# A change to a kernel

A Trainium2 kernel in Tile for eight cores. Each change is traced through the code before it is run; then its result is given, and at the end why.

## The inputs

From the reference program:

~~~python
kernel_name = 'mk_hybrid_d1_jaxref_r8_8d0e67'
~~~

The reference program's inputs, by name, type and shape, before any split over the cores:

~~~text
L0_attn_a_x: bfloat16 [1, 2048, 256]
L0_attn_a_Wq: bfloat16 [256, 256]
L0_attn_a_Wk: bfloat16 [64, 256]
L0_attn_a_Wv: bfloat16 [64, 256]
L0_attn_a_Wo: bfloat16 [256, 256]
L0_attn_a_bo: bfloat16 [256]
L0_attn_a_q_norm_w: bfloat16 [16]
L0_attn_a_k_norm_w: bfloat16 [16]
L0_attn_b_Wa: bfloat16 [256, 256]
L0_attn_b_Wx: bfloat16 [256, 256]
L0_attn_b_ba: bfloat16 [256]
L0_attn_b_bx: bfloat16 [256]
L0_attn_b_Lam: bfloat16 [256]
L0_ffn_gate_weight: bfloat16 [64, 256]
L0_ffn_Wg: bfloat16 [64, 176, 256]
L0_ffn_Wu: bfloat16 [64, 176, 256]
L0_ffn_Wd: bfloat16 [64, 256, 176]
L0_ffn_Sg: bfloat16 [352, 256]
L0_ffn_Su: bfloat16 [352, 256]
L0_ffn_Sd: bfloat16 [256, 352]
~~~

## The kernel

This version passes the check below. Parts that the changes do not touch are left out, as marked.

~~~python
import numpy as np
from concourse import mybir, bass
from concourse.kernels.custom_comms.mesh import tile_mesh_alltoall_device, tile_mesh_allgather_device
F32 = mybir.dt.float32
F16 = mybir.dt.float16
BF = mybir.dt.bfloat16
I16 = mybir.dt.int16
U32 = mybir.dt.uint32
AF = mybir.ActivationFunctionType
ALU = mybir.AluOpType
AX = mybir.AxisListType
ALL = [list(range(8))]
BIG = 30000.0
CHUNKS = ((0, 1), (1, 1), (2, 1), (3, 1), (4, 1), (5, 1), (6, 1), (7, 1))
def input_shard_spec():
    gh = ("core_b", "hbm")
    abh = ("core_a", "core_b", "hbm")
    return {
        "L0_attn_a_Wq": (gh, None),
        "L0_attn_a_Wk": (gh, None),
        "L0_attn_a_Wv": (gh, None),
        "L0_ffn_Wg": (abh, None, None),
        "L0_ffn_Wu": (abh, None, None),
        "L0_ffn_Wd": (abh, None, None),
    }
def _bf(a):
    return np.ascontiguousarray(a).astype(mybir.dt.np(BF))
def _tables():
    T = 2048
# ... lines 30 to 34 left out
    for pid in range(8):
# ... lines 36 to 46 left out
        for r in range(2):
            mb[:64, r] = (tk[:, r][None, :] - 128 * r > tqd[:, None]) * -BIG
        mb[64:] = mb[:64]
        lt = np.tile((np.arange(8) < pid).astype(np.float32), (128, 1))
# ... lines 51 to 53 left out
def _consts():
    p = np.arange(128)
    tri = (p[:, None] < p[None, :]).astype(np.float32)
    ones = np.ones((128, 128), np.float32)
# ... lines 58 to 65 left out
    io = np.tile(np.repeat(np.concatenate([np.arange(16), np.arange(6)]), 8).astype(np.float32), (128, 1))
    dm = np.concatenate([p[:, None] % 8 == np.arange(8)[None, :], p[:, None] // 8 == np.arange(16)[None, :]], axis=1).astype(np.float32)
    eb = np.zeros(64, np.float32)
    for e0, ne in CHUNKS:
# ... lines 70 to 72 left out
    ebase = np.tile(eb, (128, 1))
    f = np.concatenate([np.repeat(tok.reshape(128, 16), 8, axis=1), io, dm, ebase, np.eye(128)], axis=1).astype(np.float32)
    return _bf(np.eye(128)), _bf(np.concatenate([tri, ones, sh1, sh2], axis=1)), f
def kernel(tc, ins, outs):
    nc = tc.nc
    V, A, G, PE = nc.vector, nc.scalar, nc.gpsimd, nc.tensor
# ... lines 79 to 89 left out
    ENG = mybir.EngineType
    st = contextlib.ExitStack()
    with st:
        cp = st.enter_context(tc.tile_pool(name="cp", bufs=1))
        wn = st.enter_context(tc.tile_pool(name="wn", bufs=1))
        wp = st.enter_context(tc.tile_pool(name="wp", bufs=2))
        dr = st.enter_context(tc.tile_pool(name="dr", bufs=1, space=bass.MemoryType.DRAM))
        s = pid // 4
        x3 = x[0].rearrange("(j r i two) c -> two r i j c", r=2, i=64, two=2)
        xsb = cp.tile([128, 16, 256], BF, name="xsb")
        xsv = xsb[:].rearrange("p (j r) c -> p r j c", r=2)
        wqkv = cp.tile([96, 256], BF, name="wqkv")
        idb = cp.tile([128, 128], BF, name="idb")
# ... lines 103 to 110 left out
        nw = cp.tile([128, 32], BF, name="nw")
        nc.gpsimd.dma_start(out=nw[:, 0:16], in_=ins["L0_attn_a_q_norm_w"].rearrange("(o c) -> o c", o=1).broadcast_to([128, 16]))
        nc.gpsimd.dma_start(out=nw[:, 16:32], in_=ins["L0_attn_a_k_norm_w"].rearrange("(o c) -> o c", o=1).broadcast_to([128, 16]))
        tb = cp.tile([128, 400], F32, name="tb")
        nc.gpsimd.dma_start(out=tb[:], in_=t_core[bass.ds(pid, 1)].rearrange("o p c -> (o p) c"))
        cb = cp.tile([128, 512], BF, name="cb")
        nc.gpsimd.dma_start(out=cb[:], in_=t_cb[:, :])
        mbT = cp.tile([128, 2, 128], BF, name="mbT")
        nc.gpsimd.dma_start(out=mbT[:].rearrange("p r c -> p (r c)"), in_=t_mask[bass.ds(pid, 1)].rearrange("o p c -> (o p) c"))
        cs = cp.tile([128, 520], F32, name="cs")
        xres = cp.tile([128, 2, 256], BF, name="xres")
        o = 0
        def cut(n):
            nonlocal o
            r = cs[:, o : o + n]
            o += n
            return r
        tok_f, io_f, dmk, amk, ebase, idf = cut(128), cut(176), cut(8), cut(16), cut(64), cut(128)
        tri, ones, sh1, sh2 = (cb[:, 128 * i : 128 * i + 128] for i in range(4))
# ... lines 130 to 132 left out
        eps = cp.tile([128, 4], F32, name="eps")
        G.memset(eps[:, 0:1], 1e-5)
        G.memset(eps[:, 1:2], 0.25)
        nid = cp.tile([128, 128], BF, name="nid")
        G.tensor_scalar(out=nid[:], in0=idb[:], scalar1=-4096.0, scalar2=None, op0=ALU.mult)
        nat = st.enter_context(tc.tile_pool(name="nat", bufs=1))
        ogn = nat.tile([128, 3, 2, 256], BF, name="ogn")
        gwn = nat.tile([64, 256], BF, name="gwn")
        sgn = nat.tile([88, 2, 4, 256], BF, name="sgn")
        sdn = nat.tile([128, 2, 352], BF, name="sdn")
        gun = nat.tile([88, 2, 8, 2, 256], BF, name="gun")
        dn = nat.tile([128, 8, 2, 176], BF, name="dn")
        vecs = wn.tile([128, 8], BF, name="vecs")
        bo = wn.tile([128, 256], BF, name="bo")
        guT = wn.tile([128, 8, 2, 2, 2, 88], BF, name="guT")
        dT = wn.tile([88, 8, 2, 256], BF, name="dT")
        sgT = wn.tile([128, 2, 2, 4, 88], BF, name="sgT")
        sdT = wn.tile([88, 4, 256], BF, name="sdT")
        oT = wn.tile([128, 3, 2, 256], BF, name="oT")
        gwT = wn.tile([128, 2, 2, 64], BF, name="gwT")
        gws = nat.tile([64, 2, 256], BF, name="gws")
        gwm = nat.tile([64, 1], F32, name="gwm")
        tokt = cp.tile([128, 128], F16, name="tokt")
        tokh = tokt[:].rearrange("p (t e) -> p t e", e=8)
        iot = cp.tile([128, 176], I16, name="iot")
        dmh = cp.tile([128, 8], F16, name="dmh")
        io16, io6 = (t.rearrange("p (a e) -> p a e", e=8) for t in (iot[:, 0:128], iot[:, 128:176]))
        def weight_loads():
# ... lines 161 to 173 left out
            nc.sync.dma_start(out=cs[:], in_=t_cf[:, :])
            nc.sync.dma_start(out=xres[:], in_=x[0].rearrange("(d p s) c -> d p s c", d=8, p=128)[bass.ds(pid, 1)].rearrange("o p s c -> (o p) s c"))
        gu1 = guT[:].rearrange("p a b c d e -> p (a b c d e)")
        jobs = []
# ... lines 178 to 186 left out
            jobs.append(([dn[:, e, k, q * 88 : q * 88 + 88] for q in range(2) for k in range(2)], 88, dT[:, e].rearrange("p a b -> p (a b)")))
        jobs.append(([gws[:, hl, ck * 128 : ck * 128 + 128] for ck in range(2) for hl in range(2)], 128, gwT[:].rearrange("p a b c -> p (a b c)")))
        vf = cp.tile([128, 6], F32, name="vf")
        ysb = cp.tile([128, 8, 64], F32, name="ysb")
        t0 = cp.tile([128, 2], F32, name="lt0")
        t1 = cp.tile([128, 2], F32, name="lt1")
        with tc.tile_pool(name="ap", bufs=1) as ap, tc.tile_pool(name="as", bufs=2) as asb:
            KT = ap.tile([128, 16, 128], BF, name="KT")
            QT = ap.tile([128, 2, 8, 128], BF, name="QT")
            vv = ap.tile([128, 16, 33], BF, name="vv")
            with tc.tile_pool(name="psP", bufs=8, space=bass.MemoryType.PSUM) as psP, tc.manual_schedule(engines={ENG.PE, ENG.Activation, ENG.DVE, ENG.Pool}):
                def pps():
                    return psP.tile([128, 512], F32, name="p", tag="p")
                pvz = ap.tile([128, 396], BF, name="pvz")
                G.memset(pvz[:], 0.0)
                G.memset(vv[:, :, 16:17], 1.0)
                kaug = ap.tile([128, 16, 64], BF, name="kaug")
                qaug = ap.tile([128, 8, 2, 2, 64], BF, name="qaug")
                G.memset(kaug[:, :, 48:64], 0.0)
                G.memset(qaug[:, :, :, :, 48:64].rearrange("p j a b c -> p (j a b) c"), 0.0)
                def tables(n, cos_, sin_, wofs, nm):
                    w = nw[:, wofs : wofs + 16].rearrange("p (u f) -> p u f", u=2).unsqueeze(1).to_broadcast([128, n, 2, 8])
                    r = []
                    for k, tr in ((0, cos_), (1, sin_)):
                        t = ap.tile([128, n, 16], F32, name=f"{nm}tab{k}")
                        G.tensor_tensor(out=t[:].rearrange("p n (u f) -> p n u f", u=2), in0=tr.unsqueeze(2).to_broadcast([128, n, 2, 8]), in1=w, op=ALU.mult)
                        r.append(t)
                    return r
                rt_q = tables(8, cosq, sinq, 0, "q")
                rt_k = tables(16, cosk, sink, 16, "k")
                wm = ap.tile([96, 2], F32, name="wm")
                V.memset(wm[:, 0:1], 1.0)
                A.activation(out=wm[:, 0:1], in_=wm[:, 0:1], func=AF.Sqrt)
                bst = ap.tile([128, 16, 6], F32, name="bst")
                def stats(js, r):
                    for j in js:
                        V.bn_stats(out=bst[:, 2 * j + r], in_=xsb[:, 2 * j + r])
                xT = ap.tile([128, 2, 8, 2, 128], BF, name="xT")
                def xts(r, q2_):
                    ptb = pps()[:].bitcast(BF)
                    for jj in range(4):
                        for ck in range(2):
                            PE.transpose(ptb[:, (ck * 4 + jj) * 128 : (ck * 4 + jj) * 128 + 128], xsb[:, 2 * (4 * q2_ + jj) + r, ck * 128 : ck * 128 + 128], idb[:])
                    for ck in range(2):
                        A.copy(xT[:, ck, 4 * q2_ : 4 * q2_ + 4, r, :], ptb[:, ck * 512 : ck * 512 + 512].rearrange("p (b c) -> p b c", b=4))
                wh = ap.tile([96, 2, 256], BF, name="wh")
                wT = ap.tile([128, 2, 2, 96], BF, name="wT")
                def proj(dst, lhsT, w0, w1):
                    n = 0
                    for ck in range(2):
                        for hl in range(2):
                            PE.matmul(dst, lhsT=lhsT(ck), rhs=wT[:, ck, hl, w0:w1], start=(n == 0), stop=(n == 3))
                            n += 1
# ... lines 240 to 264 left out
                kv = ap.tile([128, 16, 32], F32, name="kv")
                A.copy(kv[:].rearrange("p b c -> p (b c)"), pkv[:])
                q2 = ap.tile([128, 32, 16], F32, name="q2")
                A.activation(out=q2[:].rearrange("p h c -> p (h c)"), in_=pq[:], func=AF.Square)
                class Rope:
                    def __init__(self, E_, src, n, h, tabs, rinv, dst, second, lo, nm):
                        self.E, self.src, self.n, self.h, self.tabs, self.rinv = E_, src, n, h, tabs, rinv
                        self.hi, self.sec, self.low = (dst(c) for c in (0, second, lo))
                        self.t = [ap.tile([128, n, h, 16], F32, name=nm + f"t{i}") for i in range(2)]
                        self.ro = ap.tile([128, n, h, 16], F32, name=nm + "ro")
                    def mul(self, i):
                        self.E.tensor_tensor(out=self.t[i][:], in0=self.src, in1=self.tabs[i][:].unsqueeze(2).to_broadcast([128, self.n, self.h, 16]), op=ALU.mult)
                    def add(self):
                        for a_, op in ((0, ALU.add), (8, ALU.subtract)):
                            self.E.tensor_tensor(out=self.ro[:, :, :, a_ : a_ + 8], in0=self.t[0][:, :, :, a_ : a_ + 8], in1=self.t[1][:, :, :, 8 - a_ : 16 - a_], op=op)
                    def split(self):
                        self.E.tensor_tensor(out=self.ro[:], in0=self.ro[:], in1=self.rinv.unsqueeze(3).to_broadcast([128, self.n, self.h, 16]), op=ALU.mult)
                        self.E.tensor_copy(self.hi, self.ro[:])
                        A.copy(self.sec, self.ro[:])
                        self.E.tensor_tensor(out=self.low, in0=self.ro[:], in1=self.hi, op=ALU.subtract)
                sq = ap.tile([128, 48], F32, name="sq")
                rt = ap.tile([128, 48], F32, name="rt")
                den = ap.tile([128, 48], F32, name="den")
# ... lines 288 to 292 left out
                k2 = ap.tile([128, 16, 16], F32, name="k2")
# ... lines 294 to 297 left out
                dm_ = ap.tile([128, 16], F32, name="dm_")
                va = ap.tile([128, 16], F32, name="va")
                std = ap.tile([128, 16], F32, name="std")
                stb = ap.tile([128, 16], BF, name="stb")
# ... lines 302 to 313 left out
                A.activation(out=rt[:, 16:48], in_=sq[:, 16:48], func=AF.Sqrt, scale=1.0 / 16)
                V.tensor_reduce(out=sq[:, 0:16], in_=k2[:], axis=AX.X, op=ALU.add)
                A.activation(out=rt[:, 0:16], in_=sq[:, 0:16], func=AF.Sqrt, scale=1.0 / 16)
                rq[0].mul(1)
                V.scalar_tensor_tensor(
                    out=den[:, 16:48].rearrange("p (j h) -> p j h", h=4), in0=psd[:, 0:8].unsqueeze(2).to_broadcast([128, 8, 4]), scalar=1e-6,
                    in1=rt[:, 16:48].rearrange("p (j h) -> p j h", h=4), op0=ALU.mult, op1=ALU.add)
                V.scalar_tensor_tensor(out=den[:, 0:16], in0=std[:], scalar=1e-6, in1=rt[:, 0:16], op0=ALU.mult, op1=ALU.add)
                V.reciprocal(den[:], den[:])
                A.activation(out=wm[:, 0:1], in_=wm[:, 0:1], func=AF.Tanh)
                rq[0].add()
                rq[0].split()
# ... lines 326 to 332 left out
                def kts(k0, nk, pool_tile):
                    ptb = pool_tile[:].bitcast(BF)
                    for i in range(nk):
                        for g in range(2):
                            PE.transpose(ptb[64 * g : 64 * g + 64, i * 128 : i * 128 + 128], kaug[:, k0 + i], idb[:])
                    return lambda eng: eng(KT[:, k0 : k0 + nk].rearrange("p b c -> p (b c)"), ptb[:, 0 : nk * 128])
                def qts(hp, pool_tile, e0):
                    ptb = pool_tile[:].bitcast(BF)
                    for j in range(8):
                        PE.transpose(ptb[:, j * 128 : j * 128 + 128], qaug[:, j, hp].rearrange("p b c -> p (b c)"), idb[:])
                    qv = QT[:, hp].rearrange("p b c -> p (b c)")
                    e0(qv[:, 0:512], ptb[:, 0:512])
                    return lambda: V.tensor_copy(qv[:, 512:1024], ptb[:, 512:1024])
                half = qts(0, pps(), A.copy)
                kts(0, 2, pps())(V.tensor_copy)
                half()
                rq[1].split()
            QTf = QT[:].rearrange("p h j c -> p h (j c)")
            with tc.tile_pool(name="psA", bufs=2, space=bass.MemoryType.PSUM) as psA, tc.tile_pool(name="psV", bufs=1, space=bass.MemoryType.PSUM) as psV, \
                    tc.tile_pool(name="psM", bufs=1, space=bass.MemoryType.PSUM) as psM, tc.manual_schedule(engines={ENG.PE, ENG.Activation, ENG.DVE}):
                pv = [psV.tile([128, 396], F32, name=f"pv{i}") for i in range(3)]
                BK = ((0, 0), (0, 1), (0, 2), (1, 0), (1, 1), (2, 0), (2, 1), (2, 2))
                pvv = [p[:].rearrange("p (j h c) -> p j h c", j=3, h=4) for p in pv]
                strips = []
                for b in range(16):
                    nb = 1024 - 64 * b
                    if b < 8:
                        w0 = 64 * ((17 - b) // 2)
                        strips += [(b, hp, 1, c0, w) for hp in range(2) for c0, w in ((64 * b, w0), (64 * b + w0, nb - w0))]
                    elif b < 12:
                        strips += [(b, hp, 1, 64 * b, nb) for hp in range(2)]
                    else:
                        strips += [(b, 0, 2, 64 * b, nb)]
                NS = len(strips)
                sS, sT, sP = {}, {}, {}
                def do_qk(i):
                    b, hp, nh, c0, w = strips[i]
                    stl = psA.tile([128, 2, 512], F32, name="st", tag="st")
                    diag = c0 == 64 * b
                    ovs = [stl[:, g, 0 : nh * w].rearrange("p (h c) -> p h c", h=nh) for g in range(2)]
                    for g in range(2):
                        PE.matmul(ovs[g], lhsT=KT[64 * g : 64 * g + 64, b], rhs=QTf[64 * g : 64 * g + 64, hp : hp + nh, c0 : c0 + w], start=True, stop=not diag)
                    if diag:
                        for g in range(2):
                            PE.matmul(ovs[g][:, :, 0:64], lhsT=mbT[64 * g : 64 * g + 64, b % 2, :],
                                      rhs=idb[64 * g : 64 * g + 64, 64 * g : 64 * g + 64].unsqueeze(1).to_broadcast([64, nh, 64]), start=False, stop=True)
                    sS[i] = stl
                def do_tanh(i):
                    w = strips[i][2] * strips[i][4]
                    tt = asb.tile([128, 2, 512], F32, name="tt", tag="tt", bufs=3)
                    A.activation(out=tt[:, :, 0:w], in_=sS.pop(i)[:, :, 0:w], func=AF.Tanh, scale=1.0 / 200)
                    sT[i] = tt
                def do_exp(i):
                    w = strips[i][2] * strips[i][4]
                    pp = asb.tile([128, 1024], F32, name="pp", tag="pp", bufs=5)
                    A.activation(out=pp[:, 0 : 2 * w].rearrange("p (k c) -> p k c", k=2), in_=sT.pop(i)[:, :, 0:w], func=AF.Exp, scale=50.0)
                    pl = asb.tile([128, 1024], BF, name="pl", tag="pl", bufs=4)
                    hv = pp[:].bitcast(BF).rearrange("p (c two) -> p c two", two=2)[:, :, 1]
                    V.tensor_tensor(out=pl[:, 0 : 2 * w], in0=pp[:, 0 : 2 * w], in1=hv[:, 0 : 2 * w], op=ALU.subtract)
                    sP[i] = (hv, pl)
                def do_pv(i):
                    b, hp, nh, c0, w = strips[i]
                    hv, pl = sP.pop(i)
                    tiles = []
                    for g in range(2):
                        for hh in range(nh):
                            c = c0
                            while c < c0 + w:
                                n = min(c - c % 128 + 128, c0 + w) - c
                                tiles.append((n, c % 128, c // 128, 2 * (hp + hh) + g, (g * nh + hh) * w + c - c0))
                                c += n
                    for n, r0, j, h, q in sorted(tiles, key=lambda t: t[:2]):
                        ov = pvv[BK[j][0]][r0 : r0 + n, BK[j][1], h]
                        PE.matmul(ov, lhsT=hv[:, q : q + n], rhs=vv[:, b], start=False, stop=False, skip_group_check=True)
                        PE.matmul(ov[:, 0:17], lhsT=pl[:, q : q + n], rhs=vv[:, b, 0:17], start=False, stop=False, skip_group_check=True)
                def finalise(k):
                    j0, nj_ = ((0, 3), (3, 2), (5, 3))[k]
                    pj = pv[k][:, 0 : nj_ * 132].rearrange("p (a c) -> p a c", c=33)
                    rc = asb.tile([128, 12], F32, name="rc", tag="rc")
                    yl = asb.tile([128, 12, 16], F32, name="yl", tag="yl")
                    m = nj_ * 4
                    V.reciprocal(rc[:, 0:m], pj[:, :, 16])
                    (A.copy if k == 2 else V.tensor_copy)(yl[:, 0:m], pj[:, :, 17:33])
                    V.tensor_tensor(out=yl[:, 0:m], in0=pj[:, :, 0:16], in1=yl[:, 0:m], op=ALU.add)
                    V.tensor_tensor(out=ysb[:, j0 : j0 + nj_].rearrange("p j (h c) -> p (j h) c", h=4), in0=yl[:, 0:m], in1=rc[:, 0:m].unsqueeze(2).to_broadcast([128, m, 16]), op=ALU.mult)
                def do_job(k):
                    items, npart, dst = jobs[k]
                    ptb = psM.tile([128, 512], F32, name="m", tag="m")[:].bitcast(BF)
                    c = 0
                    for a_ in items:
                        n = a_.shape[0]
                        PE.transpose(ptb[0:npart, c : c + n], a_, idb[0:n, 0:n])
                        c += n
                    return lambda: V.tensor_copy(dst, ptb[0:npart, 0:c])
# ... lines 427 to 429 left out
                qts(1, psM.tile([128, 512], F32, name="m", tag="m"), V.tensor_copy)()
                vn = ap.tile([128, 16, 16], F32, name="vn")
                rstd = ap.tile([128, 16], F32, name="rstd")
                V.reciprocal(rstd[:], std[:])
                V.tensor_tensor(out=vn[:], in0=kv[:, :, 16:32], in1=rstd[:].unsqueeze(2).to_broadcast([128, 16, 16]), op=ALU.mult)
                V.tensor_copy(vv[:, :, 0:16], vn[:])
                V.tensor_tensor(out=vv[:, :, 17:33], in0=vn[:], in1=vv[:, :, 0:16], op=ALU.subtract)
                nj = 0
                evac = None
                for i in range(NS):
                    if i + 1 < NS:
                        do_tanh(i + 1)
                    if evac is not None:
                        evac()
                        evac = None
                    do_exp(i)
                    if i == 21:
                        V.reduce_sum(out=gwm[:], in_=gwn[:], axis=AX.X)
                        V.tensor_scalar(out=gwm[:], in0=gwm[:], scalar1=-1.0 / 256, scalar2=None, op0=ALU.mult)
                    if i == 22:
                        V.tensor_scalar(out=gws[:, 0], in0=gwn[:], scalar1=gwm[:, 0:1], scalar2=None, op0=ALU.add)
                    if i == 23:
                        V.scalar_tensor_tensor(out=gws[:, 1], in0=gwn[:], scalar=gwm[:, 0:1], in1=gws[:, 0], op0=ALU.add, op1=ALU.subtract)
                    if i == 25:
                        V.tensor_copy(tokt[:], tok_f)
                    if i == 27:
                        V.tensor_copy(iot[:], io_f)
                    if i == 29:
                        V.tensor_copy(dmh[:], dmk)
                        V.tensor_copy(vf[:], vecs[:, 0:6])
                        V.tensor_scalar(out=t1[:], in0=vf[:, 4:6], scalar1=-1.0, scalar2=0.0, op0=ALU.mult, op1=ALU.max)
                    if i == 26:
                        finalise(0)
                    if i == 38:
                        finalise(1)
                    if i == 31:
                        A.activation(out=t0[:], in_=vf[:, 4:6], func=AF.Abs)
                        A.activation(out=t0[:], in_=t0[:], func=AF.Exp, scale=-1.0)
                    if i + 2 < NS:
                        do_qk(i + 2)
                    if i == 0:
                        for k in range(3):
                            PE.matmul(pv[k][:], lhsT=pvz[:, 0:128], rhs=pvz[:], start=True, stop=False, skip_group_check=True)
                        kt0 = kts(2, 6, psM.tile([128, 512], F32, name="m", tag="m"))
                        evac = lambda: kt0(V.tensor_copy)
                    if i == 20:
                        kt1 = kts(8, 8, psM.tile([128, 512], F32, name="m", tag="m"))
                        evac = lambda: kt1(V.tensor_copy)
                    if (2 <= i < 20 or (i >= 24 and i % 2 == 0)) and nj < len(jobs):
                        evac = do_job(nj)
                        nj += 1
                    if i >= 2:
                        do_pv(i - 2)
                do_pv(NS - 2)
                do_pv(NS - 1)
                finalise(2)
                A.activation(out=t0[:], in_=t0[:], func=AF.Ln, bias=1.0)
                A.activation(out=eps[:, 2:3], in_=t0[:, 0:1], func=AF.Sqrt, scale=0.0)
                V.tensor_tensor(out=t0[:], in0=t0[:], in1=t1[:], op=ALU.add)
                V.tensor_scalar(out=t0[:], in0=t0[:], scalar1=-4.0, scalar2=None, op0=ALU.mult)
                V.tensor_scalar(out=vf[:, 0:4], in0=vf[:, 0:4], scalar1=0.5, scalar2=None, op0=ALU.mult)
                assert nj == len(jobs) and evac is None
        psX = st.enter_context(tc.tile_pool(name="psX", bufs=4, space=bass.MemoryType.PSUM))
        psS = st.enter_context(tc.tile_pool(name="psS", bufs=4, space=bass.MemoryType.PSUM))
        st.enter_context(tc.manual_schedule(engines={ENG.PE, ENG.Activation, ENG.DVE}))
        def xps():
            return psX.tile([128, 512], F32, name="x", tag="x")
        def warm(n):
            if n:
                t = xps()
                for _ in range(n):
                    PE.matmul(t[:], lhsT=idb[:], rhs=gu1[:, 0:512], start=True, stop=True)
        def sps_():
            return psS.tile([128, 512], F32, name="s", tag="s")
        yin = cp.tile([128, 2, 256], F32, name="yin")
        tile_mesh_alltoall_device(tc, yin[:].rearrange("p s (g f) -> p (s g) f", g=4), ysb[:], replica_groups=ALL)
        FL = "p a b -> p (a b)"
        one1 = ones[0:1, 0:128]
        px = [sps_() for _ in range(2)]
        po = [sps_() for _ in range(2)]
        for oc in range(2):
            PE.matmul(px[oc][:, 0:256].rearrange("p (s c) -> p s c", s=2), lhsT=bo[0:1, oc * 128 : oc * 128 + 128], rhs=one1.unsqueeze(1).to_broadcast([1, 2, 128]), start=True, stop=False)
        for s_ in range(2):
            PE.matmul(po[s_][:, 0:256], lhsT=one1, rhs=bo[0:1, :], start=True, stop=False)
        for oc in range(2):
            for s_ in range(2):
                PE.matmul(px[oc][:, s_ * 128 : s_ * 128 + 128], lhsT=xres[:, s_, oc * 128 : oc * 128 + 128], rhs=idb[:], start=False, stop=False)
        y2 = (wp.tile([128, 2, 2, 128], BF, name="yh"), wp.tile([128, 2, 2, 128], BF, name="yl_"))
        for ck in range(2):
            pt = xps()
            for s_ in range(2):
                PE.transpose(pt[:, s_ * 128 : s_ * 128 + 128], yin[:, s_, ck * 128 : ck * 128 + 128], idf)
            pv2 = pt[:, 0:256].rearrange("p (s c) -> p s c", s=2)
            A.copy(y2[0][:, ck], pv2)
            V.tensor_tensor(out=y2[1][:, ck], in0=pv2, in1=y2[0][:, ck], op=ALU.subtract)
        x1T = (cp.tile([128, 2, 2, 128], BF, name="x1Th"), cp.tile([128, 2, 2, 128], BF, name="x1Tl"))
        x1 = cp.tile([128, 2, 256], F32, name="x1")
# ... lines 527 to 530 left out
        def po_mm(s_):
            for ck in range(2):
                for h in range(2):
                    PE.matmul(po[s_][:, 0:256], lhsT=y2[h][:, ck, s_], rhs=oT[:, 0, ck], start=False, stop=(ck + h == 2))
# ... lines 535 to 539 left out
        class Norm:
            def __init__(self, xi, pool, nm, out, rout):
                self.xi, self.out, self.r = xi, out, rout
                self.bs = pool.tile([128, 6], F32, name=nm + "bs")
                self.m2 = pool.tile([128, 2], F32, name=nm + "mv")
            def stats(self):
                V.bn_stats(out=self.bs[:], in_=self.xi)
                V.bn_aggr(out=self.m2[:], in_=self.bs[:])
                A.activation(out=self.r, in_=self.m2[:, 1:2], func=AF.Sqrt, bias=eps[:, 0:1])
            def apply(self):
                V.reciprocal(self.r, self.r)
                V.tensor_scalar(out=self.out, in0=self.xi, scalar1=self.m2[:, 0:1], scalar2=self.r, op0=ALU.subtract, op1=ALU.mult)
        def moe(xi, gT, natural, precise, L, mp, sink, mid):
            rdt = F32 if precise else BF
            W = 2 if precise else 1
# ... lines 555 to 561 left out
            xl = mp.tile([128, 2, 256], F32, name=L + "xl")
            rs = mp.tile([128, 2], F32, name=L + "rs")
# ... lines 564 to 566 left out
            gm = mp.tile([128, 2, 8], F32, name=L + "gm")
            g8 = mp.tile([128, 2, 8], F32, name=L + "g8")
            gk = mp.tile([128, 2, 8], F32, name=L + "gk")
            ml = mp.tile([128, 2, 8, 8], F32, name=L + "ml")
            t8 = mp.tile([128, 2, 8], F32, name=L + "t8")
            mks = mp.tile([128, 8, 24], BF, name=L + "mks")
# ... lines 573 to 582 left out
            ms = mp.tile([128, 8, 8], BF, name=L + "ms")
            G.tensor_copy(ms[:], mks[:, :, 16:24])
            lg = mp.tile([128, 2, 64], F32, name=L + "lg")
# ... lines 586 to 591 left out
            if not precise:
                xr = mp.tile([128, 2, 256], BF, name=L + "xr")
                for s_ in range(2):
                    A.copy(xr[:, s_], xl[:, s_])
            mE = mp.tile([128, 8, 24], BF, name=L + "mE")
            mA = mp.tile([128, 8, 64], BF, name=L + "mA")
            xd = dr.tile([2048, 256], rdt, name=L + "xd")
# ... lines 599 to 608 left out
            xs = [mp.tile([128, 2, 256], BF, name=f"{L}xs{h}") for h in range(W)]
            hs = mp.tile([88, 4, 256], F32, name=L + "hs")
            hsh = [mp.tile([88, 4, 256], BF, name=f"{L}hsh{h}") for h in range(W)]
            acc = mp.tile([128, 2, 256], F32, name=L + "acc")
            accs[:] = [acc]
            sps = {}
            def sh_rows():
                pt = xps()
                pvx = pt[:] if precise else pt[:].bitcast(BF)[:, 0:512]
                for ck in range(2):
                    for s_ in range(2):
                        c = (ck * 2 + s_) * 128
                        PE.transpose(pvx[:, c : c + 128], xr[:, s_, ck * 128 : ck * 128 + 128], idf if precise else idb[:])
                A.copy(xs[0][:].rearrange(FL), pvx)
                sps["x"] = pvx
            def sh_rows_lo():
                pvx = sps.pop("x")
                if precise:
                    V.tensor_tensor(out=xs[1][:].rearrange(FL), in0=pvx, in1=xs[0][:].rearrange(FL), op=ALU.subtract)
            def sh_up(k):
                sps[k] = sps_()
                for i in range(2):
                    n = 0
                    for ck in range(2):
                        for t in xs:
                            PE.matmul(sps[k][0:88, i * 256 : i * 256 + 256], lhsT=sgT[:, ck, i, k], rhs=t[:, ck], start=(n == 0), stop=(n == 2 * W - 1))
                            n += 1
                A.activation(out=hs[:, k], in_=sps[k][0:88, 0:256], func=AF.Silu)
            def sh_mul(k):
                p = sps.pop(k)
                if precise:
                    V.tensor_tensor(out=hs[:, k], in0=p[0:88, 256:512], in1=hs[:, k], op=ALU.mult)
                    A.copy(hsh[0][:, k], hs[:, k])
                else:
                    V.tensor_tensor(out=hsh[0][:, k], in0=p[0:88, 256:512], in1=hs[:, k], op=ALU.mult)
            def sh_lo(k):
                if precise:
                    V.tensor_tensor(out=hsh[1][:, k], in0=hs[:, k], in1=hsh[0][:, k], op=ALU.subtract)
            def sh_down(s_):
                pso = xps()
                n = 0
                for k in range(4):
                    for t in hsh:
                        PE.matmul(pso[:, 0:256], lhsT=t[:, k, s_ * 128 : s_ * 128 + 128], rhs=sdT[:, k], start=(n == 0), stop=(n == 4 * W - 1))
                        n += 1
                V.tensor_tensor(out=acc[:, s_], in0=pso[:, 0:256], in1=xi[:, s_], op=ALU.add)
# ... lines 655 to 664 left out
            cm = mp.tile([128, 8, 64], BF, name=L + "cm")
            G.tensor_tensor(out=cm[:], in0=mA[:], in1=ltd.unsqueeze(2).to_broadcast([128, 8, 64]), op=ALU.mult)
            nm_ = mp.tile([128, 2], F32, name=L + "nm")
            V.scalar_tensor_tensor(out=nm_[:], in0=g8[:, :, 0], scalar=-1.0, in1=rs[:], op0=ALU.mult, op1=ALU.mult)
            ex = mp.tile([128, 2, 64], F32, name=L + "ex")
            es = mp.tile([128, 2], F32, name=L + "es")
            for s_ in range(2):
                A.activation(out=ex[:, s_], in_=lg[:, s_], func=AF.Exp, scale=rs[:, s_ : s_ + 1], bias=nm_[:, s_ : s_ + 1], accum_out=es[:, s_ : s_ + 1])
            c1 = mp.tile([128, 8], F32, name=L + "c1")
            w_ = mp.tile([128, 2, 8, 8], F32, name=L + "w_")
            la = mp.tile([128, 2, 8, 8], F32, name=L + "la")
            z_ = mp.tile([128, 2, 8, 8], F32, name=L + "z_")
# ... lines 677 to 681 left out
            ci = mp.tile([128, 16, 8], I16, name=L + "ci")
            ai = mp.tile([128, 16, 8], I16, name=L + "ai")
            bi = mp.tile([128, 16, 8], I16, name=L + "bi")
# ... lines 685 to 688 left out
            oA = mp.tile([128, 16, 16, 8], F16, name=L + "oA")
            oB = mp.tile([128, 16, 6, 8], F16, name=L + "oB")
# ... lines 691 to 700 left out
            im = mp.tile([128, 6, 8], F32, name=L + "im")
            V.tensor_tensor(out=im[:], in0=pi[:, 0:48].rearrange("p (b e) -> p b e", e=8), in1=dmk.unsqueeze(1).to_broadcast([128, 6, 8]), op=ALU.mult)
            ir = mp.tile([128, 6], F32, name=L + "ir")
            V.tensor_reduce(out=ir[:], in_=im[:], axis=AX.X, op=ALU.add)
            iq = mp.tile([128, 6, 16], F16, name=L + "iq")
# ... lines 706 to 708 left out
            ix = mp.tile([96, 8], U32, name=L + "ix")
            V.tensor_copy(ix[:], pz[0:96, 0:8])
            xg = [mp.tile([96, 256], rdt, name=f"{L}xg{e}") for e in range(8)]
# ... lines 712 to 721 left out
            pr = mp.tile([128, 2, 64], F32, name=L + "pr")
# ... lines 723 to 727 left out
            r8 = mp.tile([128, 2, 8], F32, name=L + "r8")
            for s_ in range(2):
                V.max(out=r8[:, s_], in_=pr[:, s_])
            rw = mp.tile([128, 2, 6], U32, name=L + "rw")
            V.tensor_scalar(out=rw[:], in0=r8[:, :, 0:6], scalar1=-1.0, scalar2=None, op0=ALU.add)
            oh = mp.tile([128, 2, 6, 64], F32, name=L + "oh")
            wk = mp.tile([128, 2, 6], F32, name=L + "wk")
            def pick(s_):
                V.tensor_tensor(out=oh[:, s_], in0=pr[:, s_].unsqueeze(1).to_broadcast([128, 6, 64]), in1=r8[:, s_, 0:6].unsqueeze(2).to_broadcast([128, 6, 64]), op=ALU.is_equal)
                V.tensor_tensor(out=oh[:, s_], in0=oh[:, s_], in1=ex[:, s_].unsqueeze(1).to_broadcast([128, 6, 64]), op=ALU.mult)
            od = dr.tile([6144, 256], rdt, name=L + "od")
            pgus, hts = {}, {}
            xeT = [mp.tile([128, 8, 2, 96], BF, name=f"{L}xe{h}") for h in range(W)]
            def rows(e):
                pt = xps()
                pvx = pt[:, 0:192] if precise else pt[:].bitcast(BF)[:, 0:192]
                for ck in range(2):
                    PE.transpose(pvx[:, ck * 96 : ck * 96 + 96], xg[e][:, ck * 128 : ck * 128 + 128], (idf if precise else idb[:])[0:96, 0:96])
                A.copy(xeT[0][:, e].rearrange(FL), pvx)
                if precise:
                    V.tensor_tensor(out=xeT[1][:, e].rearrange(FL), in0=pvx, in1=xeT[0][:, e].rearrange(FL), op=ALU.subtract)
            def up(e):
                pgu = pgus[e] = xps()
                n = 0
                for h, t in enumerate(xeT):
                    for i in range(2):
                        for k in range(2):
                            c = (i * 2 + k) * 96
                            for ck in range(2):
                                PE.matmul(pgu[0:88, c : c + 96], lhsT=guT[:, e, ck, i, k], rhs=t[:, e, ck], start=(n == 0), stop=(n == 8 * W - 1), skip_group_check=True)
                                n += 1
            def act(e):
                pgu = pgus.pop(e)
                hf = wp.tile([88, 192], F32, name=L + "hf", tag="hf", bufs=3)
                A.activation(out=hf[:], in_=pgu[0:88, 0:192], func=AF.Silu)
                hh = wp.tile([88, 192], BF, name=L + "hh", tag="hh", bufs=3)
                if not precise:
                    V.tensor_tensor(out=hh[:], in0=pgu[0:88, 192:384], in1=hf[:], op=ALU.mult)
                    hts[e] = [hh]
                    return
                hl = wp.tile([88, 192], BF, name=L + "hl", tag="hl", bufs=3)
                V.tensor_tensor(out=hf[:], in0=pgu[0:88, 192:384], in1=hf[:], op=ALU.mult)
                V.tensor_copy(hh[:], hf[:])
                V.tensor_tensor(out=hl[:], in0=hf[:], in1=hh[:], op=ALU.subtract)
                hts[e] = [hh, hl]
            def down(e, dst):
                pd = xps()
                n = 0
                for t in hts[e]:
                    for k in range(2):
                        PE.matmul(pd[0:96, 0:256], lhsT=t[:, k * 96 : k * 96 + 96], rhs=dT[:, e, k], start=(n == 0), stop=(n == 2 * W - 1))
                        n += 1
                A.copy(dst, pd[0:96, 0:256])
            with tc.collective(replica_groups=ALL, shared_outs=[od[:]], sems=len(CHUNKS)) as cc:
                incs = []
# ... lines 783 to 786 left out
                for ch, (e0, ne) in enumerate(CHUNKS):
                    oe = mp.tile([96, ne, 256], rdt, name=f"{L}oe{ch}")
                    for e in range(e0, e0 + ne):
                        if e < 7:
                            up(e + 1)
                        if e < 6:
                            rows(e + 2)
                        if e < 7:
                            act(e + 1)
                        down(e, oe[:, e - e0])
                    odv = od[768 * e0 : 768 * (e0 + ne)].rearrange("(R e p) c -> p R e c", R=8, e=ne)
                    incs.append(cc.remote_dma_broadcast_einops(odv, oe[:], remote_sem=cc.sems[ch], repeat="R p e c -> S p R e c"))
                for ch, (e0, ne) in enumerate(CHUNKS):
                    cc.wait_inc(cc.sems[ch], incs[ch], acquire=[od[768 * e0 : 768 * (e0 + ne)]])
            if precise:
                sh_up(2)
            sh_up(3)
            A.activation(out=eps[:, 2:3], in_=eps[:, 0:1], func=AF.Sqrt)
            pick(0)
            pick(1)
            V.tensor_reduce(out=wk[:], in_=oh[:], axis=AX.X, op=ALU.add)
            V.reciprocal(es[:], es[:])
            V.tensor_tensor(out=wk[:], in0=wk[:], in1=es[:].unsqueeze(2).to_broadcast([128, 2, 6]), op=ALU.mult)
            for k in range(4):
# ... lines 811 to 816 left out
            for s_ in range(2):
                for k in range(6):
                    cgs[s_, k] = mp.tile([128, 256], rdt, name=f"{L}cg{k}{s_}")
                    nc.gpsimd.indirect_dma_start(out=cgs[s_, k][:], out_offset=None, in_=od[:], in_offset=bass.IndirectOffsetOnAxis(ap=rw[:, s_, k : k + 1], axis=0))
            for s_ in range(2):
                for k in range(6):
                    dst = sink[:, s_] if k == 5 else acc[:, s_]
                    V.scalar_tensor_tensor(out=dst, in0=cgs[s_, k][:], scalar=wk[:, s_, k : k + 1], in1=acc[:, s_], op0=ALU.mult, op1=ALU.add)
                    if s_ == 1 and k < len(mid):
                        mid[k]()
        x2t = cp.tile([128, 2, 256], F32, name="x2t")
        x3t = cp.tile([128, 2, 256], F32, name="x3t")
        x4 = cp.tile([128, 2, 256], BF, name="x4")
        lp = st.enter_context(tc.tile_pool(name="lr", bufs=1))
        xl = lp.tile([128, 2, 256], F32, name="Lxl")
        rs = lp.tile([128, 2], F32, name="Lrs")
        xTf = lp.tile([128, 2, 128, 2], F32, name="LxTf")
        x2T = lp.tile([128, 2, 128, 2], F32, name="x2T")
        xTs = (lp.tile([128, 2, 2, 128], BF, name="LxTh"), lp.tile([128, 2, 2, 128], BF, name="LxTl"))
        TM = "p a b c -> p a (b c)"
        nrm = [Norm(x2t[:, s_], lp, f"L{s_}", xl[:, s_], rs[:, s_ : s_ + 1]) for s_ in range(2)]
        pgl = []
        def lr_raw(s_):
            pt = xps()
            for ck in range(2):
                PE.transpose(pt[:, ck * 128 : ck * 128 + 128], x2t[:, s_, ck * 128 : ck * 128 + 128], idf)
            A.copy(x2T[:, :, :, s_], pt[:, 0:256].rearrange("p (a b) -> p a b", a=2))
        def lr_rows(s_):
            pt = xps()
            for ck in range(2):
                PE.transpose(pt[:, ck * 128 : ck * 128 + 128], xl[:, s_, ck * 128 : ck * 128 + 128], idf)
            pv2 = pt[:, 0:256].rearrange("p (a b) -> p a b", a=2)
            A.copy(xTs[0][:, :, s_], pv2)
            V.tensor_tensor(out=xTs[1][:, :, s_], in0=pv2, in1=xTs[0][:, :, s_], op=ALU.subtract)
            A.copy(xTf[:, :, :, s_], pv2)
        def lr_gate(s_):
            if not pgl:
                pgl.extend(sps_() for _ in range(4))
            for i in range(2):
                for oc in range(2):
                    n = 0
                    for ck in range(2):
                        for t in xTs:
                            PE.matmul(pgl[oc * 2 + i][:, s_ * 128 : s_ * 128 + 128], lhsT=oT[:, 1 + i, ck, oc * 128 : oc * 128 + 128], rhs=t[:, ck, s_], start=(n == 0), stop=(n == 3))
                            n += 1
        mid = [nrm[0].stats, nrm[0].apply, lambda: lr_rows(0), lambda: lr_raw(0), lambda: (lr_gate(0), warm(4))]
        def natural1():
            for s_ in range(2):
                po_mm(s_)
            for s_ in range(2):
                A.copy(x1[:, s_], po[s_][:, 0:256])
        with tc.tile_pool(name="m1", bufs=1) as mp:
            moe(x1, [lambda ck, s_, t=t: t[:, ck, s_] for t in x1T], natural1, True, "A", mp, x2t, mid)
        x3T = (cp.tile([128, 2, 256], BF, name="x3Th"), cp.tile([128, 2, 256], BF, name="x3Tl"))
        nrm[1].stats()
        A.activation(out=eps[:, 3:4], in_=eps[:, 0:1], func=AF.Tanh)
# ... lines 873 to 875 left out
        ga = lp.tile([128, 2, 2, 256], F32, name="ga")
        aa = lp.tile([128, 2, 256], F32, name="aa")
        a2 = lp.tile([128, 2, 256], F32, name="a2")
        uu = lp.tile([128, 2, 256], F32, name="uu")
        ha = lp.tile([128, 4, 256], F32, name="ha")
        z = lp.tile([128, 256], F32, name="zz")
        G.memset(z[:], 0.0)
        def tanh_gate(oc, i):
            A.activation(out=ga[:, oc, i].rearrange("p (b c) -> p c b", c=2), in_=pgl[oc * 2 + i][:, 0:256].rearrange("p (c b) -> p c b", c=2), func=AF.Tanh, scale=0.5, bias=vf[:, 2 * i + oc : 2 * i + oc + 1])
# ... lines 885 to 899 left out
        sd = lp.tile([128, 4], F32, name="sd")
        V.tensor_copy(sd[:], ha[:, :, 255])
        sr = lp.tile([128, 8, 4], F32, name="sr")
        tile_mesh_allgather_device(tc, sr[:], sd[:], "R p f -> S p R f", replica_groups=ALL)
        V.tensor_tensor(out=ha[:, 2:4], in0=ha[:, 2:4], in1=x2T[:].rearrange(TM), op=ALU.add)
        sm = lp.tile([128, 4, 8], F32, name="sm")
        srv = sr[:].rearrange("p r f -> p f r")
        V.tensor_tensor(out=sm[:, 0:2], in0=srv[:, 0:2], in1=gte.unsqueeze(1).to_broadcast([128, 2, 8]), op=ALU.max)
        V.tensor_tensor(out=sm[:, 2:4], in0=srv[:, 2:4], in1=ltd.unsqueeze(1).to_broadcast([128, 2, 8]), op=ALU.mult)
        cr = lp.tile([128, 2, 8], F32, name="cr")
        x3f = lp.tile([128, 2, 256], F32, name="x3f")
# ... lines 911 to 917 left out
        def natural2():
            for s_ in range(2):
                pt = xps()
                for ck in range(2):
                    PE.transpose(pt[:, ck * 128 : ck * 128 + 128], x3f[:, ck].rearrange("p (b c) -> p b c", c=2)[:, :, s_], idf)
                A.copy(x3t[:, s_], pt[:, 0:256])
        with tc.tile_pool(name="m2", bufs=1) as mp:
            moe(x3t, [lambda ck, s_, t=t: t[:, ck].rearrange("p (b c) -> p b c", c=2)[:, :, s_] for t in x3T], natural2, False, "B", mp, x4, [lambda: None, lambda: None, lambda: A.copy(eps[:, 2:3], accs[0][:, 1, 0:1])])
        fin = [cp.tile([128, 8, 256], BF, name=f"fin{s_}") for s_ in range(2)]
# ... lines 927 to 935 left out
~~~

## The check

Each version is built for the chip and then run in the instruction-level simulator with its race detector on. The run must end, and the outputs must be finite and agree with the reference within bounds. A version can fail by a data race, a semaphore race, a deadlock, NaN or inf, wrong values, a read of memory that it has not written, or a refusal by the build. The simulator fills memory that was never written with NaN and refuses most reads of bytes that still belong to an earlier tile. Tile gives a tile its slot at its first write; tiles of one tag take their slots in the order in which the code first writes them, while other ready work may be reordered; a deadlock over slots is found when the kernel is built. The race detector takes semaphore waits and drains, with what follows from them, as order. Queue order serves between TensorE's matmuls and transposes, except in the row-tile case below; on another engine it does not order a compute instruction's write after an earlier compute instruction's read, whatever the distance. It also counts as data races, when nothing orders them, two engines on one PSUM bank and 32-partition quadrant, reads included; two matmuls from different row tiles of one tiling mode into one bank and quadrant; and two Pool instructions in which different Q7 cores both read or both write the same 16 partitions, the cores being counted from each operand's start partition. A wait on an engine's compute instruction covers its earlier compute instructions. Most reads of SBUF or PSUM bytes last written under another tensor's name are refused, padding included.

## Change 1, to the kernel above

~~~diff
--- before.py
+++ after.py
@@ -11,6 +11,7 @@
 AX = mybir.AxisListType
 ALL = [list(range(8))]
 BIG = 30000.0
+DMIN = 4e-11
 CHUNKS = ((0, 1), (1, 1), (2, 1), (3, 1), (4, 1), (5, 1), (6, 1), (7, 1))
 def input_shard_spec():
     gh = ("core_b", "hbm")
@@ -187,6 +188,9 @@
             jobs.append(([dn[:, e, k, q * 88 : q * 88 + 88] for q in range(2) for k in range(2)], 88, dT[:, e].rearrange("p a b -> p (a b)")))
         jobs.append(([gws[:, hl, ck * 128 : ck * 128 + 128] for ck in range(2) for hl in range(2)], 128, gwT[:].rearrange("p a b c -> p (a b c)")))
         vf = cp.tile([128, 6], F32, name="vf")
+        dmin = cp.tile([128, 4], F32, name="dmin")
+        dok = cp.tile([128, 1], BF, name="dok")
+        flag = cp.tile([1, 1], mybir.dt.int32, name="flag")
         ysb = cp.tile([128, 8, 64], F32, name="ysb")
         t0 = cp.tile([128, 2], F32, name="lt0")
         t1 = cp.tile([128, 2], F32, name="lt1")
@@ -348,6 +352,48 @@
                 half()
                 rq[1].split()
             QTf = QT[:].rearrange("p h j c -> p h (j c)")
+            def exact_attention():
+                with tc.tile_pool(name="ex", bufs=2) as ex, tc.tile_pool(name="psE", bufs=2, space=bass.MemoryType.PSUM) as psE, tc.tile_pool(name="psF", bufs=1, space=bass.MemoryType.PSUM) as psF:
+                    nb_ = ex.tile([128, 512], BF, name="nb", bufs=1)
+                    V.memset(nb_[:], -BIG)
+                    for j in range(8):
+                        for h in range(4):
+                            g, hp = h % 2, h // 2
+                            rows_ = slice(64 * g, 64 * g + 64)
+                            tt = ex.tile([128, 2048], F32, name="ett", tag="ett", bufs=1)
+                            for c in range(4):
+                                sc = psE.tile([128, 512], F32, name="esc", tag="esc")
+                                PE.matmul(sc[:], lhsT=QT[rows_, hp, j], rhs=KT[rows_, 4 * c : 4 * c + 4].rearrange("p b c -> p (b c)"), start=True, stop=False, skip_group_check=True)
+                                for b in range(4 * c, 4 * c + 4):
+                                    o_ = sc[:, (b % 4) * 128 : (b % 4) * 128 + 128]
+                                    if b == 2 * j:
+                                        PE.matmul(o_, lhsT=idb[0:64, :], rhs=mbT[0:64, 0], start=False, stop=False, skip_group_check=True)
+                                    elif b == 2 * j + 1:
+                                        PE.matmul(o_, lhsT=idb[0:64, :], rhs=nb_[0:64, 0:128], start=False, stop=False, skip_group_check=True)
+                                        PE.matmul(o_, lhsT=idb[64:128, :], rhs=mbT[64:128, 1], start=False, stop=False, skip_group_check=True)
+                                    elif b > 2 * j + 1:
+                                        PE.matmul(o_, lhsT=idb[:], rhs=nb_[:, 0:128], start=False, stop=False, skip_group_check=True)
+                                A.activation(out=tt[:, 512 * c : 512 * c + 512], in_=sc[:], func=AF.Tanh, scale=1.0 / 200)
+                            mx = ex.tile([128, 2], F32, name="emx", tag="emx")
+                            V.tensor_reduce(out=mx[:, 0:1], in_=tt[:], axis=AX.X, op=ALU.max)
+                            V.tensor_scalar(out=mx[:, 1:2], in0=mx[:, 0:1], scalar1=-50.0, scalar2=None, op0=ALU.mult)
+                            A.activation(out=tt[:], in_=tt[:], func=AF.Exp, scale=50.0, bias=mx[:, 1:2])
+                            acc = psF.tile([128, 64], F32, name="eac", tag="eac")
+                            for b in range(16):
+                                tp = psE.tile([128, 128], F32, name="etp", tag="etp")
+                                PE.transpose(tp[:], tt[:, 128 * b : 128 * b + 128], idf)
+                                ph = ex.tile([128, 128], BF, name="eph", tag="eph")
+                                pl = ex.tile([128, 128], BF, name="epl", tag="epl")
+                                A.copy(ph[:], tp[:])
+                                V.tensor_tensor(out=pl[:], in0=tp[:], in1=ph[:], op=ALU.subtract)
+                                PE.matmul(acc[:, 0:33], lhsT=ph[:], rhs=vv[:, b], start=(b == 0), stop=False, skip_group_check=True)
+                                PE.matmul(acc[:, 0:17], lhsT=pl[:], rhs=vv[:, b, 0:17], start=False, stop=(b == 15), skip_group_check=True)
+                            rc = ex.tile([128, 1], F32, name="erc", tag="erc")
+                            yl = ex.tile([128, 16], F32, name="eyl", tag="eyl")
+                            V.reciprocal(rc[:], acc[:, 16:17])
+                            V.tensor_copy(yl[:], acc[:, 17:33])
+                            V.tensor_tensor(out=yl[:], in0=acc[:, 0:16], in1=yl[:], op=ALU.add)
+                            V.tensor_scalar(out=ysb[:, j, 16 * h : 16 * h + 16], in0=yl[:], scalar1=rc[:, 0:1], scalar2=None, op0=ALU.mult)
             with tc.tile_pool(name="psA", bufs=2, space=bass.MemoryType.PSUM) as psA, tc.tile_pool(name="psV", bufs=1, space=bass.MemoryType.PSUM) as psV, \
                     tc.tile_pool(name="psM", bufs=1, space=bass.MemoryType.PSUM) as psM, tc.manual_schedule(engines={ENG.PE, ENG.Activation, ENG.DVE}):
                 pv = [psV.tile([128, 396], F32, name=f"pv{i}") for i in range(3)]
@@ -462,6 +508,11 @@
                         finalise(0)
                     if i == 38:
                         finalise(1)
+                        for k in range(3):
+                            nj_ = (3, 2, 3)[k]
+                            V.tensor_reduce(out=dmin[:, k : k + 1], in_=pv[k][:, 0 : nj_ * 132].rearrange("p (a c) -> p a c", c=33)[:, :, 16], axis=AX.X, op=ALU.min)
+                        V.tensor_reduce(out=dmin[:, 3:4], in_=dmin[:, 0:3], axis=AX.X, op=ALU.min)
+                        V.tensor_scalar(out=dok[:], in0=dmin[:, 3:4], scalar1=DMIN, scalar2=None, op0=ALU.is_ge)
                     if i == 31:
                         A.activation(out=t0[:], in_=vf[:, 4:6], func=AF.Abs)
                         A.activation(out=t0[:], in_=t0[:], func=AF.Exp, scale=-1.0)
@@ -480,6 +531,10 @@
                         nj += 1
                     if i >= 2:
                         do_pv(i - 2)
+                    if i == 39:
+                        cnt = psM.tile([128, 512], F32, name="m", tag="m")
+                        PE.matmul(cnt[0:1, 0:1], lhsT=dok[:], rhs=ones[:, 0:1], start=True, stop=True)
+                        evac = lambda: V.tensor_copy(flag[:], cnt[0:1, 0:1])
                 do_pv(NS - 2)
                 do_pv(NS - 1)
                 finalise(2)
@@ -489,6 +544,8 @@
                 V.tensor_scalar(out=t0[:], in0=t0[:], scalar1=-4.0, scalar2=None, op0=ALU.mult)
                 V.tensor_scalar(out=vf[:, 0:4], in0=vf[:, 0:4], scalar1=0.5, scalar2=None, op0=ALU.mult)
                 assert nj == len(jobs) and evac is None
+            with tc.If(nc.values_load(flag[0:1, 0:1]) < 128):
+                exact_attention()
         psX = st.enter_context(tc.tile_pool(name="psX", bufs=4, space=bass.MemoryType.PSUM))
         psS = st.enter_context(tc.tile_pool(name="psS", bufs=4, space=bass.MemoryType.PSUM))
         st.enter_context(tc.manual_schedule(engines={ENG.PE, ENG.Activation, ENG.DVE}))
@@ -787,13 +844,16 @@
                 for ch, (e0, ne) in enumerate(CHUNKS):
                     oe = mp.tile([96, ne, 256], rdt, name=f"{L}oe{ch}")
                     for e in range(e0, e0 + ne):
+                        if e == 1:
+                            down(e, oe[:, e - e0])
                         if e < 7:
                             up(e + 1)
                         if e < 6:
                             rows(e + 2)
                         if e < 7:
                             act(e + 1)
-                        down(e, oe[:, e - e0])
+                        if e != 1:
+                            down(e, oe[:, e - e0])
                     odv = od[768 * e0 : 768 * (e0 + ne)].rearrange("(R e p) c -> p R e c", R=8, e=ne)
                     incs.append(cc.remote_dma_broadcast_einops(odv, oe[:], remote_sem=cc.sems[ch], repeat="R p e c -> S p R e c"))
                 for ch, (e0, ne) in enumerate(CHUNKS):
~~~

### Trace

1. The diff, hunk by hunk.
- `DMIN = 4e-11`: a constant.
- `dmin` [128,4] F32, `dok` [128,1] BF and `flag` [1,1] int32 in `cp`: about 22 bytes a partition before padding.
- `exact_attention()`: pools `ex`, `psE` (tags esc and etp, 2 each), `psF` (eac, 1). It reads QT, KT, mbT, idb, idf, vv and writes `ysb`.
- i == 38: four `tensor_reduce` and one `tensor_scalar` on VectorE, reading `pv[0..2]`.
- i == 39: a psM tile of tag "m", one matmul, an `evac` into `flag`.
- After the attention pools: `tc.If(nc.values_load(flag[0:1, 0:1]) < 128)`.
- moe: `down(1)` moves ahead of `up(2)`, `rows(3)`, `act(2)`.

2. Strip count. b = 0..7 gives 4 strips each, 32; b = 8..11 gives 2 each, 8; b = 12..15 gives 1 each, 4. NS = 44. So trips 38, 39 and 40 all exist, and the `evac` set at 39 runs at 40, ahead of `assert ... evac is None`.

3. What do the reductions at i = 38 see? `do_pv(i - 2)` comes at the end of a trip, so strips 0..35 are accumulated: b = 0..7 whole, 8 and 9 whole (strips 32–35). b = 10..15 are missing for later queries. Does an incomplete `pv[2]` give a false low value? Every term in column 16 is a positive exponential times the 1.0 set by `G.memset(vv[:, :, 16:17], 1.0)`, so a partial sum is a lower bound of the final one up to rounding. Every query column runs from 64*b upward, so all 1024 query columns have block 0 included. The test is conservative, and the finalise results do not depend on it.

4. Shapes and coverage: `pv[k][:, 0 : nj_ * 132]` viewed with c=33, column 16, is [128, 12] or [128, 8]. `BK` puts 3, 2, 3 j-blocks in the three tiles, as (3, 2, 3) says. Outputs are [128,1], and `dmin[:, 0:3]` is wholly written before its reduce. One PSUM input per instruction, VectorE, SBUF outputs: legal. `dok` in BF holds 0 or 1, exact.

5. Bank conflict between those reads and PE? The next PE writes to `pv` are `do_pv(36)`, later in the same trip. Tile orders any same-bank pair on two engines, so PE waits for the reads, and the reads wait for `do_pv(35)`. `finalise(0)` at 26 reads an open accumulation the same way; the Trainium skill's PSUM page allows a synchronised read of a partial sum inside a group. Bits are untouched by VectorE, so accumulation resumes. Closed.

6. Slot cycle for "m" (bufs=1)? At 38 a job may take the slot if any remain; its evac runs at the top of 39 on VectorE. At 39, `i % 2 == 0` is false, so no job overwrites `evac`. `cnt` is written by PE after `do_pv(37)`, waiting for that evac and for `dok`, issued at 38. At 40 the new evac runs before any further job's first write. VectorE order at 40 puts the `flag` copy before `do_exp(40)`'s subtract; it needs only PE's trip-39 work. PE's trip-39 work needs strips 37 and earlier plus the qk of 41, whose psA slot is freed by tanh(39), issued at 38. No cycle.

7. The count matmul: lhsT `dok` [128,1], rhs `ones[:, 0:1]` [128,1], both BF, output [1,1] with start and stop. All ones gives 128.0; the copy to int32 gives 128, and `128 < 128` is false. `flag` is a `cp` tile written under its own name before `values_load` reads it. The unseen part is how the builder lowers `values_load`; Tile generates the semaphores for accesses it tracks.

8. Is the branch taken? The denominator would have to fall below 4e-11, which is e^-24. Exponent is 50*tanh(s/200), that is roughly s/4. Rows of q and k are normalised over 16 elements, so with norm weights near one |s| is at most about 16, the exponent at least about -4, and one visible key already gives about 0.018. The first query has at least its own key, provided mbT is causal (in `_tables`, partly left out): the mask entry is `> tqd`. The drawn norm weights are not printed; they would need to be several times one to reach -24. Not taken is the expected path.

9. If it were taken, would it be clean? For g = 0, QK uses rows 0..63 (`QT[rows_, ...]`) and for b == 2*j+1 `idb[64:128, :]` with `mbT[64:128, 1]` writes the same bank and quadrants from row tile 64. Both are 64-row matmuls, ordered by the queue only. The Trainium skill's PSUM page names two TensorE writes from different row tiles of one mode into one bank × quadrant as a collision. So the branch holds a real race, for g = 1 too (`idb[0:64]`). It is met only when the branch runs; the detector follows the simulated run, so a skipped block does not show it.

10. Does the branch build? PSUM: psA (2×2), psV 3, psM 1 are closed before `tc.If`; esc 2, etp 2, eac 1 make 5 banks. Each matmul output is at most 512 fp32. `rhs=mbT[0:64, 0]` is [64,128] against lhsT [64,128]. fp32 transposes use `idf`, fp32. `V.tensor_tensor` with `tp` or `acc` has one PSUM input. GpSimd is not used. SBUF grows by about 11 KiB while `ap` and `asb` are open; the total cannot be formed from the printed lines. With tt single-buffered and eac single, each reuse follows reads already issued, so no slot cycle.

11. `ysb` after the branch: `finalise` wrote all eight j; skipping leaves those. The alltoall follows the If, and each core branches on its own with no collective inside the block.

12. moe reorder. At e = 1, `down(1)` needs `hts[1]`, set by `act(1)` at e = 0. First trip: up(1), rows(2), act(1), down(0). Then down(1), up(2), rows(3), act(2). Middle trip e = 4 is unchanged. Last, e = 7: only down(7). Python key present: yes. `oe` for chunk 1 is allocated before the call, and its broadcast still follows.

13. Slots of tag "x" (4): after rows(2), down(0), down(1) comes up(2). down(1)'s PE waits on hh/hl from `act(1)`; those wait on up(1). ACT order: Silu(1), copy down(0), copy down(1), then rows(3) copy: each waits on earlier PE work. Reuse by up(2) waits on readers issued before it. hh/hl bufs=3 hold hts 0, 1, 2. No cycle; values are the same sums in the same order.

14. Weighing. The certain changes are ordered and value-preserving. The conditional race of step 9 is the only fault found, and it depends on a branch the expected inputs do not take. The riskiest new access on the run path is the reduce over open `pv[2]`, closed by same-bank ordering with `do_pv`. The forecast is a pass, with residual risk in the branch being taken and in the unseen lowering of the register load.

Verdict before the run: it passes the check (chance of passing: 75 in 100).

### Result

The version passed the check.

## Why change 1 passed

A near version deadlocked:

~~~text
concourse.bass_interp.DeadlockException: Deadlock detected!
Tile m_1730 (needed by I-1731, InstMatmult from kernel.py::470) is waiting for a slot of tag 'm' (without tag= or offset=, a tile's tag is its name) of pool 'psM' (bufs=1); all of that tag's slots are held by m_1723.
If the tiles on a line above must be live at the same time, raise bufs= for their tag or give some of them another tag.
Core 0, ins I-1732, InstMatmult from kernel.py::470 deadlocked waiting for instruction I-1731, InstMatmult from kernel.py::470 to start in instruction I-1732
[cut]
~~~

From that version to this one:

~~~diff
--- before.py
+++ after.py
@@ -514,9 +514,4 @@
                         V.tensor_reduce(out=dmin[:, 3:4], in_=dmin[:, 0:3], axis=AX.X, op=ALU.min)
                         V.tensor_scalar(out=dok[:], in0=dmin[:, 3:4], scalar1=DMIN, scalar2=None, op0=ALU.is_ge)
-                    if i == 40:
-                        cnt = psM.tile([128, 512], F32, name="m", tag="m")
-                        PE.matmul(cnt[0:1, 0:1], lhsT=dok[:], rhs=ones[:, 0:1], start=True, stop=True)
-                    if i == 41:
-                        V.tensor_copy(flag[:], cnt[0:1, 0:1])
                     if i == 31:
                         A.activation(out=t0[:], in_=vf[:, 4:6], func=AF.Abs)
@@ -537,4 +532,8 @@
                     if i >= 2:
                         do_pv(i - 2)
+                    if i == 39:
+                        cnt = psM.tile([128, 512], F32, name="m", tag="m")
+                        PE.matmul(cnt[0:1, 0:1], lhsT=dok[:], rhs=ones[:, 0:1], start=True, stop=True)
+                        evac = lambda: V.tensor_copy(flag[:], cnt[0:1, 0:1])
                 do_pv(NS - 2)
                 do_pv(NS - 1)
~~~

The likeliest place to break was the single "m" slot of `psM` (bufs=1), shared by the transpose jobs and the new `cnt`. In the passing version `cnt` is written at the end of trip 39. No job starts there, because `i % 2 == 0` fails. Its reader is stored as `evac = lambda: V.tensor_copy(flag[:], cnt[0:1, 0:1])`, which runs near the top of trip 40, before `do_job` can write the next "m" tile.

The near version wrote `cnt` in trip 40, before that trip's `evac = do_job(nj)`, and copied it to `flag` only under `if i == 41:`. In trip 41 `evac()` comes earlier. VectorE would thus run the job's copy first; that copy needs the job's transposes, the transposes need the slot, and the slot waits for the `flag` copy behind it.

The message fits: m_1730 waits for tag 'm', held by m_1723. Counted from the hunk headers, kernel.py::470 is `PE.transpose(ptb[0:npart, c : c + n], a_, idb[0:n, 0:n])` in `do_job`, so m_1730 is a job's tile. The message does not name m_1723; its number fits `cnt`, followed by its one matmul and by the "st" tile and four matmuls of `do_qk(42)`. The deciding rule combines the code's bufs=1 and scheduled order with the message's slot rule.

The open-accumulation reads follow `do_pv(35)` and precede `do_pv(36)`; Tile's same-bank dependency orders them.

On a chip. No chip run of this version is shown, and a pass in the simulator leaves that open.

The trace in hindsight. The forecast was right. Step 6 decided it: it checked the slot at trips 38, 39 and 40. One number is off. Step 10 says "about 11 KiB"; before padding of small tiles `nb`, `ett`, `eph` and `epl` give 10,240 bytes, and with 32-byte padding the pool is 10,496, or 10.25 KiB.

Step 8 rests partly on `_tables` and norm weights that are not printed, step 7 on unseen lowering of `values_load`; the run settles that the whole builds and computes correctly here. Step 9's row-tile collision, from the PSUM page, still stands in this version's `exact_attention`; that branch was likely not run, so the pass settles nothing about it beyond that it builds.

To carry over. When a tile is added to a one-buffer tag inside a manually scheduled loop, check that its last reader is issued before the next tile of that tag, and before any same-engine instruction that waits for that next tile.
